# A change to a kernel

A Trainium2 kernel in raw Bass. Each change is traced through the code before it is run; then its result is given, and at the end why.

## The inputs

From the reference program:

~~~python
kernel_name = 'mk_macaron_d2_jaxref_r8_5f0de3'
~~~

The reference program's inputs, by name, type and shape:

~~~text
L0_attn_tokens: float32 [4, 512, 128]
L0_attn_norm_w: float32 [128]
L0_attn_Wq: float32 [128, 1024]
L0_attn_Wkv: float32 [128, 2048]
L0_attn_Wout: float32 [1024, 128]
L0_attn_Wg: float32 [128, 16]
L0_ffn_W1: float32 [512, 128]
L0_ffn_b1: float32 [512]
L0_ffn_W2: float32 [128, 512]
L0_ffn_b2: float32 [128]
L1_attn_ln_gamma: float32 [128]
L1_attn_ln_beta: float32 [128]
L1_attn_w_qkv: float32 [3072, 128]
L1_attn_w_out: float32 [128, 1024]
L1_attn_b_out: float32 [128]
L1_ffn_Wg: float32 [128, 8]
L1_ffn_bg: float32 [8]
L1_ffn_W1: float32 [8, 128, 512]
L1_ffn_W2: float32 [8, 512, 128]
L1_ffn_W3: float32 [8, 128, 512]
~~~

## The kernel

This version passes the check below. Parts that the changes do not touch are left out, as marked.

~~~python
import math
from contextlib import ExitStack
import concourse.bass as bass
from concourse import mybir
from concourse.bass import ds
F32 = mybir.dt.float32
F16 = mybir.dt.float16
BF16 = mybir.dt.bfloat16
I32 = mybir.dt.int32
U32 = mybir.dt.uint32
ALU = mybir.AluOpType
ACT = mybir.ActivationFunctionType
AX = mybir.AxisListType
PHASES = ("ffn", "attn0", "ffn", "moe", "attn1", "moe")
def macaron_block(nc: bass.Bass, ins, out, phases):
    tokens = ins["L0_attn_tokens"]
    NB, SEQ, D = tokens.shape
    P = 128
    TOK = NB * SEQ
    NT = TOK // P
    TPB = SEQ // P
    CH = 512
    NCH = TOK // CH
    TPC = CH // P
    INNER = ins["L0_attn_Wq"].shape[1]
    HEADS = ins["L0_attn_Wg"].shape[1]
    DH = INNER // HEADS
    PAIRS = HEADS // 2
    ITEMS = NB * PAIRS
    DFF = ins["L0_ffn_W1"].shape[0]
    FB = DFF // P
    EXPERTS, _, H = ins["L1_ffn_W1"].shape
    HB = H // P
    TOPK = 2
    ETILES = (TOPK * TOK + EXPERTS * (P - 1)) // P
    W_UP = 64.0
    LN_EPS = 1e-5
    RMS_EPS = 2.0 ** -23
    Q_UP = W_UP * DH ** -0.5
    EXP_LIFT = 4.0
    NEG = -1e30
    assert (P, CH, 2 * DH, TPC, TPB, HB) == (128, 512, 128, 4, 4, 4) and D == P
    ctx = ExitStack()
    with ctx:
        def sb(name, shape, dt):
            return ctx.enter_context(nc.sbuf_tensor(name, shape, dt))
        def sem(name):
            return ctx.enter_context(nc.semaphore(name))
        X = sb("X", [P, NT, D], F32)
        XN = sb("XN", [P, NT, D], F32)
        XTh = sb("XTh", [P, TOK], F16)
        XTl = sb("XTl", [P, TOK], F16)
        T32 = sb("T32", [P, CH], F32)
        ident = sb("ident", [P, P], F32)
        identh = sb("identh", [P, P], F16)
        identb = sb("identb", [P, P], BF16)
        mask_qk = sb("mask_qk", [P, CH], F32)
        mask_kq = sb("mask_kq", [P, P], BF16)
        ones32 = sb("ones32", [P, P], F32)
        onesh = sb("onesh", [P, P], F16)
        sel = sb("sel", [P, P], F16)
        before = sb("before", [P, P], F16)
        neghalf = sb("neghalf", [P, NT], F32)
        bst = sb("bst", [P, NT, 6], F32)
        mv = sb("mv", [P, NT, 2], F32)
        rstd = sb("rstd", [P, NT], F32)
        pw = sb("pw", [P, 4, NT], F32)
        b1c = sb("b1c", [P, FB], F32)
        b2h = sb("b2h", [P, D], F32)
        bout = sb("bout", [P, D], F32)
        normw = sb("normw", [P, 1], F32)
        gamma = sb("gamma", [P, 1], F32)
        beta = sb("beta", [P, 1], F32)
        bgate = sb("bgate", [P, EXPERTS], F32)
        F1 = sb("F1", [P, FB, P], F16)
        F2 = sb("F2", [P, FB, D], F16)
        fsm = sb("fsm", [P, 2, 4], F32)
        WQh = sb("WQh", [P, INNER], F16)
        WQl = sb("WQl", [P, INNER], F16)
# ... lines 80 to 101 left out
        ARENA = 19712
        GRING = 3
        arena = sb("arena", [P, ARENA], F32)
        used = [0]
        def carve(shape, dt):
            size = math.prod(shape)
            words = size if dt in (F32, I32, U32) else size // 2
            at = used[0]
            used[0] += words
            assert used[0] <= ARENA, used[0]
            v = arena[:, at:at + words]
            if dt != F32:
                v = v.bitcast(dt)
            names = "abcdef"[:len(shape)]
            if len(shape) > 1:
                v = v.rearrange(f"p ({' '.join(names)}) -> p {' '.join(names)}",
                                **{c: s for c, s in zip(names, shape)})
            return v
        h32 = carve([2, CH], F32)
        HH = carve([2, FB, CH], F16)
        HL = carve([2, FB, CH], F16)
        used[0] = 0
        RING = 4
        QKh = carve([RING, 2, CH], F16)
        QKl = carve([RING, 2, CH], F16)
        VH = carve([RING, TPB, 2, DH + 2], F16)
        VL = carve([RING, TPB, 2, DH], F16)
        PCOLS = 1280
        P32 = carve([2, PCOLS], F32)
        PH = carve([2, 2, PCOLS], F16)
        PL = carve([2, 2, PCOLS], F16)
        NM = carve([2, CH], F16)
        MX = carve([TPB, 2, DH], F16)
        O32 = carve([TPB, 2, DH], F32)
        OTh = carve([CH], F16)
        OTl = carve([CH], F16)
        osc = carve([2, 2, TPB], F32)
        masked = carve([2, CH], F32)
        MX_DONE = (0, 2, 6, 8)
        used[0] = 0
        XSs = carve([NT, TOPK, 2, D], F16)
        XSt = carve([ETILES, 2 * D], F16)
        Gy = XSs.rearrange("p a b c d -> p (a b c d)").bitcast(F32)
        used[0] = NT * TOPK * D + ETILES * D
        logits = carve([NT, EXPERTS], F32)
        top8 = carve([NT, 8], F32)
        idx8 = carve([NT, 8], U32)
        idxf = carve([TOPK, NT], F32)
        hot = carve([TOPK, NT, EXPERTS], F32)
        hoth = carve([NT, EXPERTS], F16)
        prod = carve([TOPK, NT, EXPERTS], F32)
        wts = carve([4, NT], F32)
        posf = carve([TOPK, NT], F32)
# ... lines 155 to 163 left out
        SA = carve([2, H], F32)
        G32 = carve([2, H], F32)
        GH = carve([GRING, HB, P], F16)
        GL = carve([GRING, HB, P], F16)
        YS = carve([2, D], F32)
        ps = ctx.enter_context(nc.psum_tensor("ps", [P, 8, CH], F32))
        x_sorted = nc.dram_tensor("x_sorted", (ETILES * P, 2 * D), F16).ap()
        y_sorted = nc.dram_tensor("y_sorted", (ETILES * P, D), F32).ap()
# ... lines 172 to 179 left out
        s_pool_step = sem("pool_step")
# ... lines 181 to 213 left out
        s_nm_ps = sem("nm_ps")
        s_nm_sb = sem("nm_sb")
        s_st_ps = sem("st_ps")
        s_ex_p = sem("ex_p")
# ... lines 218 to 246 left out
        def stored(m, parity):
            return m * ((ETILES + 1 - parity) // 2)
        def stepper(eng, chain):
            n = [0]
            def step(ins):
                n[0] += 1
                ins.then_inc(chain, 1)
                eng.wait_ge(chain, n[0])
            return step
        plan = []
        seen = {"norm": 0, "ffn": 0, "attn": 0, "moe": 0}
# ... lines 258 to 284 left out
        NPIECE = len(pieces)
        def stage_as(i):
            src, cols = pieces[i][0], pieces[i][1]
            s = stage[:, i % 2, 0:cols]
            if len(src.shape) == 3:
                return s.rearrange("p (a b) -> p a b", a=src.shape[1])
            if len(src.shape) == 4:
                return s.rearrange("p (a b c) -> p a b c", a=src.shape[1], b=src.shape[2])
            return s
        LAGS = (0, 1, 2, 3, 4)
        def items(t):
            return tuple(t - lag if 0 <= t - lag < ITEMS else None for lag in LAGS)
        def seq_of(j):
            return j // PAIRS
        def run_items(body):
            for t in range(ITEMS + LAGS[-1]):
                body(t)
        MAX_UNITS = (((3, 0),), ((2, 0), (0, 3 * P)), ((1, 0),))
        EXP_UNITS = (((0, 0),), ((1, 0), (3, 3 * P)), ((2, 0),))
        UNIT_AT = (0, CH, 2 * CH)
        UNIT_W = (CH, CH, 2 * P)
        KEY_AT = {k: UNIT_AT[u] + at for u, unit in enumerate(EXP_UNITS) for k, at in unit}
        TLAGS = (0, 1, 3)
        def run_tiles(m, stages):
            for t in range(ETILES + TLAGS[-1]):
                for f, lag in zip(stages, TLAGS):
                    if f is not None and 0 <= t - lag < ETILES:
                        f(t - lag, ETILES * m + t - lag)
        def second_weights(i):
            bank = ps[:, 4 + i % 2, :]
            if i < 6:
                h_, l_, up = ((WQh, WQl, Q_UP), (WKh, WKl, W_UP), (WVh, WVl, W_UP))[i // 2]
                c = CH * (i % 2)
                return h_[:, c:c + CH], l_[:, c:c + CH], bank, up
            c = 4 * (i - 6)
            return WOh[:, c:c + 4], WOl[:, c:c + 4], bank.rearrange("p (c n) -> p c n", c=4), W_UP
# ... lines 321 to 349 left out
                    sp.wait_ge(s_xs_sent, 16 * TOPK * NT * (m + 1))
                    sp.wait_ge(s_zero_in, 16)
                    sp.dma_start(XSt, x_sorted.rearrange("(t p) d -> p t d", p=P)).then_inc(s_xs_in, 16)
                    base = ETILES * m
                    for t in range(ETILES):
                        sp.wait_ge(s_y_sb, base + t + 1)
                        sp.dma_start(y_sorted[t * P:(t + 1) * P, :], YS[:, t % 2, :]).then_inc(s_y_out[t % 2], 16)
            sp.wait_ge(s_x_done, len(plan))
            sp.dma_start(out.rearrange("b (t p) d -> p (b t) d", p=P), X[:]).then_inc(s_out_done, 16)
            sp.wait_ge(s_out_done, 16)
        @block.gpsimd
        def _(pool):
            g = nc.gpsimd
            step = stepper(pool, s_pool_step)
            g.memset(ones32[:], 1.0)
            g.memset(onesh[:], 1.0)
            step(g.memset(sel[:], 0.0))
            step(g.memset(sel[0:1], 1.0))
            step(g.memset(sel[DH:DH + 1], 1.0))
            g.memset(neghalf[:], -0.5)
            g.memset(mask_qk[:], 0.0)
            step(g.memset(mask_kq[:], 0.0))
            g.affine_select(out=ident[:], in_=ones32[:], pattern=[[-1, P]], compare_op=ALU.is_equal, fill=0.0,
                            base=0, channel_multiplier=1)
            g.affine_select(out=before[:], in_=onesh[:], pattern=[[1, P]], compare_op=ALU.is_gt, fill=0.0,
                            base=0, channel_multiplier=-1)
            g.affine_select(out=mask_qk[:, CH - P:CH], in_=mask_qk[:, CH - P:CH], pattern=[[-1, P]],
                            compare_op=ALU.is_ge, fill=NEG, base=0, channel_multiplier=1)
            step(g.affine_select(out=mask_kq[:], in_=mask_kq[:], pattern=[[1, P]], compare_op=ALU.is_ge, fill=NEG,
                                 base=0, channel_multiplier=-1))
            g.tensor_copy(identh[:], ident[:])
            g.iota(iota_e[:], pattern=[[0, NT], [1, EXPERTS]], base=0, channel_multiplier=0,
                   allow_small_or_imprecise_dtypes=True)
            g.iota(iota_t[:], pattern=[[1, ETILES], [0, EXPERTS]], base=0, channel_multiplier=0,
                   allow_small_or_imprecise_dtypes=True)
            step(g.memset(upto[:], 1.0))
            g.affine_select(out=upto[:], in_=upto[:], pattern=[[1, EXPERTS], [-1, EXPERTS]], compare_op=ALU.is_ge,
                            fill=0.0, base=0, channel_multiplier=0)
            step(g.tensor_copy(identb[:], ident[:]))
            pool.wait_ge(s_small_in, 16 * 7)
            step(g.tensor_scalar(b2h[:], b2h[:], 0.5, None, ALU.mult))
            g.tensor_scalar(small[:, 4:5], b2h[:, 0:1], 0.0, None, ALU.mult).then_inc(s_const_pool, 1)
            if "moe" in phases:
                zeros = XTh[:, 0:2 * D]
                step(g.memset(zeros, 0.0))
                g.dma_start(x_sorted.rearrange("(t p) d -> p t d", p=P),
                            zeros.unsqueeze(1).broadcast_to([P, ETILES, 2 * D])).then_inc(s_zero_in, 16)
                pool.wait_ge(s_zero_in, 16)
            def norm(n, twice_normed):
                pool.wait_ge(s_ln_mv, n + 1)
                var = mv[:, :, 1]
                step(g.tensor_scalar(pw[:, 0, :], var, LN_EPS, None, ALU.add))
                if twice_normed is None:
                    g.tensor_tensor(rstd[:], pw[:, 0, :], neghalf[:], ALU.pow).then_inc(s_ln_rstd, 1)
                    return
                step(g.tensor_tensor(pw[:, 1, :], pw[:, 0, :], neghalf[:], ALU.pow))
                step(g.tensor_tensor(pw[:, 2, :], pw[:, 1, :], pw[:, 1, :], ALU.mult))
                step(g.tensor_tensor(pw[:, 3, :], pw[:, 2, :], var, ALU.mult))
                step(g.tensor_scalar(pw[:, 3, :], pw[:, 3, :], twice_normed, None, ALU.add))
                step(g.tensor_tensor(pw[:, 2, :], pw[:, 3, :], neghalf[:], ALU.pow))
                g.tensor_tensor(rstd[:], pw[:, 1, :], pw[:, 2, :], ALU.mult).then_inc(s_ln_rstd, 1)
            based = [0]
            def add_to_x(row, n):
                pool.wait_ge(s_ln_xn, NCH * (n + 1))
                g.tensor_tensor(X[:], X[:], row.unsqueeze(1).broadcast_to([P, NT, D]), ALU.add
                                ).then_inc(s_x_based, 1)
                based[0] += 1
                pool.wait_ge(s_x_based, based[0])
            def ffn(n, f):
                add_to_x(b2h[:], n)
                for u in range(NCH * FB):
                    c = u // FB
                    pool.wait_ge(s_h_relu, NCH * FB * f + u + 1)
                    if c >= 2:
                        pool.wait_ge(s_dn_ps, NCH * f + c - 1)
                    g.tensor_copy(HH[:, c % 2, u % FB, :], h32[:, u % 2, :]).then_inc(s_h_hi, 1)
            def attention(n, a, second):
                if second:
                    add_to_x(bout[:], n)
                pool.wait_ge(s_ln_lo, NCH * (n + 1))
                base = a * ITEMS
                g.memset(MX, 0.0)
                g.memset(VH, 1.0).then_inc(s_att_set, 1)
                def body(t):
                    p, m, s, v, o = items(t)
                    if s is None:
                        return
                    j = base + s
                    b = s & 1
                    for u in range(3):
                        cols = slice(UNIT_AT[u], UNIT_AT[u] + UNIT_W[u])
                        if u == 0:
                            pool.wait_ge(s_ph_act, j + 1)
                        else:
                            pool.wait_ge(s_ex_p, 3 * j + u + 1)
                            g.tensor_copy(PH[:, b, :, cols], P32[:, :, cols]).then_inc(s_ph_pool, 1)
                            pool.wait_ge(s_ph_pool, 2 * j + u)
                        g.tensor_tensor(PL[:, b, :, cols], P32[:, :, cols], PH[:, b, :, cols], ALU.subtract
                                        ).then_inc(s_pl, 1)
                run_items(body)
            def moe(n, m):
                for j in range(TOPK):
                    for t in range(NT):
                        if j == 0 and t == 0:
                            pool.wait_ge(s_r_pos, m + 1)
                            pool.wait_ge(s_zero_in, 16)
# ... lines 456 to 476 left out
        def _(act):
            a_ = nc.scalar
            for i, (src, cols, view, hi, lo, up) in enumerate(pieces):
                act.wait_ge(s_w_in[i % 2], 16 * (i // 2 + 1))
                a_.activation(hi, view(stage[:, i % 2, 0:cols]), ACT.Copy, scale=up).then_inc(s_w_hi, 1)
            def norm(n, mode):
                for c in range(NCH):
                    act.wait_ge(s_ln_tp, NCH * n + c + 1)
                    o = XTh[:, c * CH:(c + 1) * CH]
                    if mode == "plain":
                        ins_ = a_.activation(o, ps[:, c % 2, :], ACT.Copy)
                    elif mode == "scaled":
                        ins_ = a_.activation(o, ps[:, c % 2, :], ACT.Copy, scale=normw[:])
                    else:
                        ins_ = a_.activation(o, ps[:, c % 2, :], ACT.Identity, scale=gamma[:], bias=beta[:])
                    ins_.then_inc(s_ln_hi, 1)
            def ffn(n, f):
                for u in range(NCH * FB):
                    act.wait_ge(s_up_ps, NCH * FB * f + u + 1)
                    if u >= 2:
                        act.wait_ge(s_h_lo, NCH * FB * f + u - 1)
                    a_.activation(h32[:, u % 2, :], ps[:, 2 + u % 2, :], ACT.Relu,
                                  bias=b1c[:, u % FB:u % FB + 1]).then_inc(s_h_relu, 1)
            def attention(n, a, second):
                base = a * ITEMS
                if second:
                    for i in range(8):
                        act.wait_ge(s_w_tp, i + 1)
                        hi, lo, src, up = second_weights(i)
                        a_.activation(hi, src, ACT.Copy, scale=up).then_inc(s_w_hi, 1)
                else:
                    act.wait_ge(s_g_ps, 1)
                    a_.activation(gates[:].rearrange("p a b -> p (a b)"), ps[:, 2, 0:NT * HEADS], ACT.Exp,
                                  scale=-1.0 / W_UP).then_inc(s_g_exp, 1)
                act.wait_ge(s_att_set, a + 1)
                def body(t):
                    p, m, s, v, o = items(t)
                    def exps(u):
                        j = base + s
                        act.wait_ge(s_st_ps, 3 * j + u + 1)
                        if s >= 1:
                            act.wait_ge(s_pl, 3 * j - 3 + u + 1)
                        a_.activation(P32[:, :, UNIT_AT[u]:UNIT_AT[u] + UNIT_W[u]], ps[:, 4:6, 0:UNIT_W[u]], ACT.Exp
                                      ).then_inc(s_ex_p, 1)
                    def p_high():
                        j = base + s
                        act.wait_ge(s_ex_p, 3 * j + 1)
                        if s >= 2:
                            act.wait_ge(s_av_ps, j - 1)
                        a_.activation(PH[:, s & 1, :, 0:CH], P32[:, :, 0:CH], ACT.Copy).then_inc(s_ph_act, 1)
                    def qk_high():
                        j = base + p
                        act.wait_ge(s_qk_ps, j + 1)
                        if p >= RING:
                            act.wait_ge(s_st_ps, 3 * (j - RING) + 3)
                        a_.activation(QKh[:, p % RING], ps[:, 0:2, :], ACT.Copy, scale=1.0 / W_UP).then_inc(s_qk_hi, 1)
                    def turned_high():
                        j = base + o
                        act.wait_ge(s_ot_ps, j + 1)
                        if o >= 1:
                            act.wait_ge(s_op_ps, j)
                        a_.activation(OTh, ps[:, 7, :], ACT.Copy).then_inc(s_oth_sb, 1)
                    def v_high():
                        j = base + p
                        act.wait_ge(s_v_ps, j + 1)
                        if p >= RING:
                            act.wait_ge(s_av_ps, j - RING + 1)
                        a_.activation(VH[:, p % RING, :, :, 0:DH],
                                      ps[:, 0, :].rearrange("p (a b c) -> p a b c", a=TPB, b=2), ACT.Copy,
                                      scale=1.0 / W_UP).then_inc(s_v_hi, 1)
                    def minus_max():
                        j = base + m
                        act.wait_ge(s_nm_ps, j + 1)
                        if m >= 2:
                            act.wait_ge(s_st_ps, 3 * (j - 2) + 3)
                        a_.activation(NM[:, m & 1], ps[:, 2, :], ACT.Copy, scale=-1.0, bias=EXP_LIFT
                                      ).then_inc(s_nm_sb, 1)
                    if s is not None:
                        exps(0)
                    if p is not None:
                        qk_high()
                    if o is not None:
                        turned_high()
                    if s is not None:
                        exps(1)
                        p_high()
                    if p is not None:
                        v_high()
                    if s is not None:
                        exps(2)
                    if m is not None:
                        minus_max()
                run_items(body)
            def moe(n, m):
                act.wait_ge(s_r_exp, 2 * m + 1)
                a_.activation(wts[:, 1, :], wts[:, 0, :], ACT.Exp).then_inc(s_r_exp, 1)
                def transposed(t, w):
                    act.wait_ge(s_t_ps, w + 1)
                    if t >= 2:
                        act.wait_ge(s_ab_ps, w - 1)
                    a_.activation(XTt[:, t % 2], ps[:, 0, 0:2 * P].rearrange("p (a b) -> p a b", a=2), ACT.Copy
                                  ).then_inc(s_t_sb, 1)
                def gate(t, w):
                    act.wait_ge(s_ab_ps, w + 1)
                    if t >= 2:
                        act.wait_ge(s_g32_rdy, w - 1)
                    a_.activation(SA[:, t % 2, :], ps[:, 1 + t % 2, :], ACT.Silu, scale=1.0 / W_UP).then_inc(s_a_sb, 1)
                run_tiles(m, (transposed, gate, None))
            for ph, n in plan:
# ... lines 586 to 593 left out
        def _(dve):
            v_ = nc.vector
            step = stepper(dve, s_dve_step)
            if "ffn" in phases:
# ... lines 598 to 602 left out
                for k in range(2):
                    step(v_.tensor_scalar(fsm[:, k, 1:2], ps[:, 0, k:k + 1], 1.0 / (DFF * D), 1e-5, ALU.mult, ALU.add))
                    step(v_.tensor_scalar(fsm[:, k, 2:3], fsm[:, k, 1:2], 0.5, None, ALU.mult))
                    step(v_.tensor_scalar(fsm[:, k, 3:4], fsm[:, k, 1:2], -0.5, None, ALU.mult))
                    w = XN[:, FB * k:FB * (k + 1), :]
                    low = XN[:, 2 * FB + FB * k:2 * FB + FB * (k + 1), :]
# ... lines 609 to 614 left out
            for i, (src, cols, view, hi, lo, up) in enumerate(pieces):
                dve.wait_ge(s_w_hi, i + 1)
                v_.scalar_tensor_tensor(lo, view(stage[:, i % 2, 0:cols]), up, hi, ALU.mult, ALU.subtract
                                        ).then_inc(s_w_lo, 1)
            def norm(n, mode):
# ... lines 620 to 630 left out
                for t in range(NT):
                    ins_ = v_.tensor_scalar(XN[:, t, :], X[:, t, :], mv[:, t, 0:1], rstd[:, t:t + 1],
                                            ALU.subtract, ALU.mult)
                    if t % TPC == TPC - 1:
                        ins_.then_inc(s_ln_xn, 1)
                for c in range(NCH):
                    dve.wait_ge(s_ln_hi, NCH * n + c + 1)
                    h = XTh[:, c * CH:(c + 1) * CH]
                    l = XTl[:, c * CH:(c + 1) * CH]
                    src = ps[:, c % 2, :]
                    if mode == "plain":
                        ins_ = v_.tensor_tensor(l, src, h, ALU.subtract)
                    elif mode == "scaled":
                        ins_ = v_.scalar_tensor_tensor(l, src, normw[:], h, ALU.mult, ALU.subtract)
                    else:
                        if c:
                            dve.wait_ge(s_ln_lo, NCH * n + c)
                        step(v_.tensor_scalar(T32[:], src, gamma[:], beta[:], ALU.mult, ALU.add))
                        ins_ = v_.tensor_tensor(l, T32[:], h, ALU.subtract)
                    ins_.then_inc(s_ln_lo, 1)
            def ffn(n, f, np_):
                def x_add(c):
                    dve.wait_ge(s_dn_ps, NCH * f + c + 1)
                    xs = X[:, TPC * c:TPC * (c + 1), :]
                    ins_ = v_.scalar_tensor_tensor(xs, ps[:, 4 + c % 2, :].rearrange("p (t d) -> p t d", t=TPC), 0.5,
                                                   xs, ALU.mult, ALU.add)
                    ins_.then_inc(s_x_att, 1)
# ... lines 658 to 666 left out
            def attention(n, a, second, xa, np_, fb):
                base = a * ITEMS
                if second:
                    dve.wait_ge(s_x_based, np_)
                    for i in range(8):
                        dve.wait_ge(s_w_hi, NPIECE + i + 1)
                        hi, lo, src, up = second_weights(i)
                        v_.scalar_tensor_tensor(lo, src, up, hi, ALU.mult, ALU.subtract).then_inc(s_w_lo, 1)
                else:
                    dve.wait_ge(s_g_exp, 1)
                    step(v_.tensor_scalar(gates[:], gates[:], 1.0, None, ALU.add))
                dve.wait_ge(s_att_set, a + 1)
                def body(t):
                    p, m, s, v, o = items(t)
                    def maxima(u):
# ... lines 682 to 686 left out
                        for i, at in MAX_UNITS[u]:
                            w = P * (i + 1)
                            for x in range(2):
                                n_ += 1
                                if n_ >= 3:
                                    dve.wait_ge(s_mx_red, n_ - 2)
                                v_.tensor_tensor_reduce(masked[:, x, 0:w], ps[:, 2 + x, at:at + w],
                                                        mask_qk[:, CH - w:CH], 1.0, NEG, ALU.add, ALU.max,
                                                        accum_out=MX[:, i, x, 0:1]).then_inc(s_mx_red, 1)
                    def qk_low():
                        j, r = base + p, p % RING
                        dve.wait_ge(s_qk_hi, j + 1)
                        v_.scalar_tensor_tensor(QKl[:, r], ps[:, 0:2, :], 1.0 / W_UP, QKh[:, r], ALU.mult, ALU.subtract
                                                ).then_inc(s_qk_lo, 1)
                    def turned_low():
                        dve.wait_ge(s_oth_sb, base + o + 1)
                        v_.tensor_tensor(OTl, ps[:, 7, :], OTh, ALU.subtract).then_inc(s_otl_sb, 1)
                    def v_low():
                        r = p % RING
                        dve.wait_ge(s_v_hi, base + p + 1)
                        v_.scalar_tensor_tensor(VL[:, r].rearrange("p a b c -> p (a b) c"),
                                                ps[:, 0, :].rearrange("p (a c) -> p a c", a=2 * TPB), 1.0 / W_UP,
                                                VH[:, r].rearrange("p a b c -> p (a b) c")[:, :, 0:DH],
                                                ALU.mult, ALU.subtract
                                                ).then_inc(s_v_lo, 1)
                    def evacuate():
# ... lines 713 to 716 left out
                        if not second:
                            q = seq_of(v) * TPB
                            h = (v % PAIRS) * 2
                            v_.tensor_tensor(osc[:, 0], den, gates[:, q:q + TPB, h:h + 2].rearrange("p a x -> p x a"),
                                             ALU.mult).then_inc(s_o_f, 1)
                            dve.wait_ge(s_o_f, fb + 2 * v + 1)
                            den = osc[:, 0]
# ... lines 724 to 730 left out
                    def add_out():
                        dve.wait_ge(s_op_ps, base + o + 1)
                        dve.wait_ge(s_x_att, xa + o)
                        q = seq_of(o) * TPB
                        xs = X[:, q:q + TPB, :]
                        v_.scalar_tensor_tensor(xs, ps[:, 1, :].rearrange("p (t d) -> p t d", t=TPB), 1.0 / W_UP, xs,
                                                ALU.mult, ALU.add).then_inc(s_x_att, 1)
                    if m is not None:
                        maxima(0)
# ... lines 740 to 753 left out
            def moe(n, m):
# ... lines 755 to 822 left out
                def result(t, w):
                    k = t % 2
                    dve.wait_ge(s_y_ps, w + 1)
                    if t >= 2:
                        dve.wait_ge(s_y_out[k], (t // 2) * 16 + 16 * stored(m, k))
                    v_.tensor_scalar(YS[:, k, :], ps[:, 5 + k, 0:D], 0.5 / W_UP, None, ALU.mult).then_inc(s_y_sb, 1)
                run_tiles(m, (None, product, result))
                dve.wait_ge(s_xs_sent, 16 * TOPK * NT * (m + 1))
# ... lines 831 to 856 left out
        def _(pe):
            mm = nc.tensor.matmul
            pe.wait_ge(s_const_pool, 1)
            if "ffn" in phases:
# ... lines 861 to 864 left out
                for k in range(2):
                    pe.wait_ge(s_f_tern, k + 1)
                    for c in range(FB):
                        ins_ = nc.tensor.transpose(ps[:, 1 + k, c * P:(c + 1) * P], XN[:, FB * k + c, :], ident[:])
                    ins_.then_inc(s_f_tp, 1)
                pe.wait_ge(s_f_got, 2)
            def norm(n):
                for c in range(NCH):
                    pe.wait_ge(s_ln_xn, NCH * n + c + 1)
                    if c >= 2:
                        pe.wait_ge(s_ln_lo, NCH * n + c - 1)
                    for i in range(TPC):
                        ins_ = nc.tensor.transpose(ps[:, c % 2, i * P:(i + 1) * P], XN[:, TPC * c + i, :], ident[:])
                    ins_.then_inc(s_ln_tp, 1)
            def split_mm(dst, sh, sl, mh, ml, inc=None):
                mm(dst, sh, mh, start=True, stop=False)
                mm(dst, sh, ml, start=False, stop=False)
                ins_ = mm(dst, sl, mh, start=False, stop=True)
                if inc is not None:
                    ins_.then_inc(inc, 1)
                return ins_
            def ffn(n, f):
                def down(c):
                    pe.wait_ge(s_h_lo, NCH * FB * f + FB * (c + 1))
                    for i in range(TPC):
                        for k in range(FB):
                            for part in (HH, HL):
                                ins_ = mm(ps[:, 4 + c % 2, i * D:(i + 1) * D], part[:, c % 2, k, i * P:(i + 1) * P],
                                          F2[:, k, :], start=(k == 0 and part is HH), stop=(k == FB - 1 and part is HL))
                    ins_.then_inc(s_dn_ps, 1)
                for c in range(NCH):
                    pe.wait_ge(s_ln_lo, NCH * n + c + 1)
                    for k in range(FB):
                        u = FB * c + k
                        if u >= 2:
                            pe.wait_ge(s_h_relu, NCH * FB * f + u - 1)
                        mm(ps[:, 2 + u % 2, :], F1[:, k, :], XTh[:, c * CH:(c + 1) * CH], start=True, stop=False)
                        mm(ps[:, 2 + u % 2, :], F1[:, k, :], XTl[:, c * CH:(c + 1) * CH], start=False, stop=True
                           ).then_inc(s_up_ps, 1)
                    if c >= 1:
                        down(c - 1)
                down(NCH - 1)
            def attention(n, a, second, xa):
                base = a * ITEMS
                pe.wait_ge(s_ln_lo, NCH * (n + 1))
                if second:
                    for i in range(8):
# ... lines 912 to 918 left out
                        for b in range(4):
# ... lines 920 to 924 left out
                            else:
                                src = stage[:, 0, (c - 24) * P:(c - 23) * P]
                            ins_ = nc.tensor.transpose(ps[:, 4 + i % 2, b * P:(b + 1) * P], src, ident[:])
                        ins_.then_inc(s_w_tp, 1)
                    pe.wait_ge(s_w_lo, NPIECE + 8)
                else:
                    pe.wait_ge(s_w_lo, NPIECE)
                    for t in range(NT):
                        tok = slice(t * P, (t + 1) * P)
                        split_mm(ps[:, 2, t * HEADS:(t + 1) * HEADS], XTh[:, tok], XTl[:, tok], WGh[:], WGl[:],
                                 s_g_ps if t == NT - 1 else None)
                    pe.wait_ge(s_g_exp, 1)
                pe.wait_ge(s_att_set, a + 1)
                def body(t):
                    p, m, s, v, o = items(t)
                    def project_qk():
                        j = base + p
                        if p >= 1:
                            pe.wait_ge(s_v_lo, j)
                        if p >= LAGS[-1] + 1:
                            pe.wait_ge(s_x_att, xa + p - LAGS[-1])
                        hp = slice((p % PAIRS) * P, (p % PAIRS + 1) * P)
                        seq = slice(seq_of(p) * SEQ, (seq_of(p) + 1) * SEQ)
                        split_mm(ps[:, 0, :], WQh[:, hp], WQl[:, hp], XTh[:, seq], XTl[:, seq])
                        split_mm(ps[:, 1, :], WKh[:, hp], WKl[:, hp], XTh[:, seq], XTl[:, seq], s_qk_ps)
                    def project_v():
                        pe.wait_ge(s_qk_lo, base + p + 1)
                        hp = slice((p % PAIRS) * P, (p % PAIRS + 1) * P)
                        for i in range(TPB):
                            k = seq_of(p) * SEQ + i * P
                            tok = slice(k, k + P)
                            split_mm(ps[:, 0, i * P:(i + 1) * P], XTh[:, tok], XTl[:, tok], WVh[:, hp], WVl[:, hp],
                                     s_v_ps if i == TPB - 1 else None)
                    def maxima(u):
                        j, r = base + m, m % RING
                        if u == 0:
                            pe.wait_ge(s_qk_hi, j + 1)
                            if m >= 1:
                                pe.wait_ge(s_nm_sb, j)
                        else:
                            pe.wait_ge(s_mx_red, 8 * j + MX_DONE[u])
                        for n_, (i, at) in enumerate(MAX_UNITS[u]):
                            for x in range(2):
                                rows = slice(x * DH, (x + 1) * DH)
                                ins_ = mm(ps[:, 2 + x, at:at + (i + 1) * P], QKh[rows, r, 0, i * P:(i + 1) * P],
                                          QKh[rows, r, 1, 0:(i + 1) * P], start=(n_ == 0),
                                          stop=(n_ == len(MAX_UNITS[u]) - 1))
                        ins_.then_inc(s_mx_ps, 1)
                    def max_rows():
                        pe.wait_ge(s_mx_red, 8 * (base + m) + 8)
                        for i in range(TPB):
                            ins_ = mm(ps[:, 2, i * P:(i + 1) * P], MX[:, i].rearrange("p x d -> p (x d)"), identh[:],
                                      start=True, stop=True)
                        ins_.then_inc(s_nm_ps, 1)
                    def scores(u):
                        j, r = base + s, s % RING
                        if u == 0:
                            pe.wait_ge(s_nm_sb, j + 1)
                            pe.wait_ge(s_qk_lo, j + 1)
                        if u or s >= 1:
                            pe.wait_ge(s_ex_p, 3 * j + u)
                        for n_, (k, at) in enumerate(EXP_UNITS[u]):
                            w = SEQ - k * P
                            blk = slice(k * P, (k + 1) * P)
                            for part in range(4):
                                for x in range(2):
                                    rows = slice(x * DH, (x + 1) * DH)
                                    if part == 3:
                                        keys, queries = sel[rows], NM[rows, s & 1, k * P:SEQ]
                                    else:
                                        keys = (QKl if part == 1 else QKh)[rows, r, 1, blk]
                                        queries = (QKl if part == 2 else QKh)[rows, r, 0, k * P:SEQ]
                                    mm(ps[:, 4 + x, at:at + w], keys, queries, start=(n_ == 0 and part == 0),
                                       stop=False)
                    def score_masks(u):
                        for n_, (k, at) in enumerate(EXP_UNITS[u]):
                            for x in range(2):
                                ins_ = mm(ps[:, 4 + x, at:at + P], identb[:], mask_kq[:], start=False,
                                          stop=(n_ == len(EXP_UNITS[u]) - 1))
                        ins_.then_inc(s_st_ps, 1)
                    def outputs(x):
                        j, r, b = base + v, v % RING, v & 1
                        if x == 0:
                            pe.wait_ge(s_pl, 3 * j + 3)
                            if v >= 1:
                                pe.wait_ge(s_o_ev, j)
                        elif v >= 1:
                            pe.wait_ge(s_otl_sb, j)
                        for i in range(TPB):
                            c = i * (DH + 1)
                            for k in range(i + 1):
                                at = KEY_AT[k] + (i - k) * P
                                ph_, pl_ = PH[:, b, x, at:at + P], PL[:, b, x, at:at + P]
                                mm(ps[:, 6 + x, c:c + DH + 1], ph_, VH[:, r, k, x, 0:DH + 1], start=(k == 0), stop=False)
                                mm(ps[:, 6 + x, c:c + DH], ph_, VL[:, r, k, x, :], start=False, stop=False)
                                ins_ = mm(ps[:, 6 + x, c:c + DH + 1], pl_, VH[:, r, k, x, 0:DH + 1], start=False,
                                          stop=(k == i))
                        if x == 1:
                            ins_.then_inc(s_av_ps, 1)
                    def turn_outputs():
                        pe.wait_ge(s_o_ev, base + o + 1)
                        for i in range(TPB):
                            ins_ = nc.tensor.transpose(ps[:, 7, i * P:(i + 1) * P],
                                                       O32[:, i].rearrange("p x d -> p (x d)"), ident[:])
                        ins_.then_inc(s_ot_ps, 1)
                    def project_out():
                        pe.wait_ge(s_otl_sb, base + o + 1)
                        if p is not None:
                            pe.wait_ge(s_qk_lo, base + p + 1)
                        elif o >= 1:
                            pe.wait_ge(s_x_att, xa + o)
                        for i in range(TPB):
                            blk = slice(i * P, (i + 1) * P)
                            split_mm(ps[:, 1, i * D:(i + 1) * D], OTh[:, blk], OTl[:, blk],
                                     WOh[:, o % PAIRS], WOl[:, o % PAIRS], s_op_ps if i == TPB - 1 else None)
                    if s is not None:
                        scores(0)
# ... lines 1042 to 1072 left out
            def moe(n, m):
                pe.wait_ge(s_ln_lo, NCH * (n + 1))
                pe.wait_ge(s_w_lo, NPIECE)
                for t in range(NT):
                    tok = slice(t * P, (t + 1) * P)
                    split_mm(ps[:, 2, t * EXPERTS:(t + 1) * EXPERTS], XTh[:, tok], XTl[:, tok], RGh[:], RGl[:],
                             s_r_ps if t == NT - 1 else None)
                pe.wait_ge(s_r_hot, 2 * m + 1)
                mm(ps[:, 3, 0:NT * EXPERTS], before[:], hoth.rearrange("p t e -> p (t e)"), start=True, stop=False)
                for t in range(NT - 1):
                    mm(ps[:, 3, (t + 1) * EXPERTS:NT * EXPERTS].rearrange("p (t e) -> p t e", e=EXPERTS), onesh[:],
                       hoth[:, t, :].unsqueeze(1).broadcast_to([P, NT - 1 - t, EXPERTS]), start=False,
                       stop=(t == NT - 2))
                for t in range(NT):
                    ins_ = mm(ps[:, 4, 0:EXPERTS], onesh[:], hoth[:, t, :], start=(t == 0), stop=(t == NT - 1))
                ins_.then_inc(s_r_rank, 1)
                pe.wait_ge(s_r_hot, 2 * m + 2)
                pe.wait_ge(s_xs_in, 16 * (m + 1))
                offsets = []
                def load_offsets(t):
                    _, at = nc.values_load_multi_w_load_instructions(
                        tile_ei[0:1, t:min(t + 8, ETILES)], engines=(mybir.EngineType.PE,), min_val=0,
                        max_val=(EXPERTS - 1) * H,
                        skip_runtime_bounds_check_because="VectorE clamps the expert to the last one before it scales")
                    offsets.extend(at)
                load_offsets(0)
                def turned(t, w):
                    if t >= 1:
                        pe.wait_ge(s_t_sb, w)
                    for part in range(2):
                        ins_ = mm(ps[:, 0, part * P:(part + 1) * P], XSt[:, t, part * D:(part + 1) * D], identh[:],
                                  start=True, stop=True)
                    ins_.then_inc(s_t_ps, 1)
# ... lines 1106 to 1143 left out
def kernel(**inputs):
# ... lines 1145 to 1150 left out
    for name, a in inputs.items():
        a = _np.ascontiguousarray(a)
        arrays[f"in_{name}"] = a
        args[name] = nc.dram_tensor(f"in_{name}", a.shape, _mybir.dt.from_np(a.dtype), kind="ExternalInput").ap()
    shape = inputs["L0_attn_tokens"].shape
    out = nc.dram_tensor("out_x", shape, _mybir.dt.float32, kind="ExternalOutput").ap()
# ... lines 1157 to 1159 left out
~~~

## The check

Each version is built for the chip and then run in the instruction-level simulator with its race detector on. The run must end, and the outputs must be finite and agree with the reference within bounds. A version can fail by a data race, a semaphore race, a deadlock, NaN or inf, wrong values, a read of memory that it has not written, or a refusal by the build. The simulator fills memory that was never written with NaN and refuses most reads of bytes that still belong to an earlier tile.

## Change 1, to the kernel above

~~~diff
--- before.py
+++ after.py
@@ -39,6 +39,7 @@
     Q_UP = W_UP * DH ** -0.5
     EXP_LIFT = 4.0
     NEG = -1e30
+    MASK_UP = 60000.0
     assert (P, CH, 2 * DH, TPC, TPB, HB) == (128, 512, 128, 4, 4, 4) and D == P
     ctx = ExitStack()
     with ctx:
@@ -53,9 +54,9 @@
         T32 = sb("T32", [P, CH], F32)
         ident = sb("ident", [P, P], F32)
         identh = sb("identh", [P, P], F16)
-        identb = sb("identb", [P, P], BF16)
         mask_qk = sb("mask_qk", [P, CH], F32)
-        mask_kq = sb("mask_kq", [P, P], BF16)
+        mask_rows = sb("mask_rows", [P, 2, P], F16)
+        mask_keys = sb("mask_keys", [P, 2, P], F16)
         ones32 = sb("ones32", [P, P], F32)
         onesh = sb("onesh", [P, P], F16)
         sel = sb("sel", [P, P], F16)
@@ -130,7 +131,7 @@
         P32 = carve([2, PCOLS], F32)
         PH = carve([2, 2, PCOLS], F16)
         PL = carve([2, 2, PCOLS], F16)
-        NM = carve([2, CH], F16)
+        NM = carve([2, 2, CH], F16)
         MX = carve([TPB, 2, DH], F16)
         O32 = carve([TPB, 2, DH], F32)
         OTh = carve([CH], F16)
@@ -368,16 +369,25 @@
             step(g.memset(sel[DH:DH + 1], 1.0))
             g.memset(neghalf[:], -0.5)
             g.memset(mask_qk[:], 0.0)
-            step(g.memset(mask_kq[:], 0.0))
+            step(g.memset(mask_rows[:], 0.0))
             g.affine_select(out=ident[:], in_=ones32[:], pattern=[[-1, P]], compare_op=ALU.is_equal, fill=0.0,
                             base=0, channel_multiplier=1)
             g.affine_select(out=before[:], in_=onesh[:], pattern=[[1, P]], compare_op=ALU.is_gt, fill=0.0,
                             base=0, channel_multiplier=-1)
-            g.affine_select(out=mask_qk[:, CH - P:CH], in_=mask_qk[:, CH - P:CH], pattern=[[-1, P]],
-                            compare_op=ALU.is_ge, fill=NEG, base=0, channel_multiplier=1)
-            step(g.affine_select(out=mask_kq[:], in_=mask_kq[:], pattern=[[1, P]], compare_op=ALU.is_ge, fill=NEG,
-                                 base=0, channel_multiplier=-1))
-            g.tensor_copy(identh[:], ident[:])
+            step(g.affine_select(out=mask_qk[:, CH - P:CH], in_=mask_qk[:, CH - P:CH], pattern=[[-1, P]],
+                                 compare_op=ALU.is_ge, fill=NEG, base=0, channel_multiplier=1))
+            step(g.tensor_copy(identh[:], ident[:]))
+            g.affine_select(out=mask_rows[:, 0, :], in_=mask_rows[:, 0, :], pattern=[[1, P]], compare_op=ALU.is_ge,
+                            fill=-MASK_UP, base=0, channel_multiplier=-1)
+            step(g.affine_select(out=mask_rows[0:DH, 1, :], in_=mask_rows[0:DH, 1, :], pattern=[[1, P]],
+                                 compare_op=ALU.is_ge, fill=-MASK_UP, base=-1, channel_multiplier=-1))
+            step(g.tensor_copy(mask_rows[DH:P, 1, :], mask_rows[DH:P, 0, :]))
+            step(g.tensor_scalar(mask_keys[:, 0, :], identh[:], MASK_UP, None, ALU.mult))
+            step(g.tensor_scalar(mask_keys[DH:P, 1, :], identh[DH:P, :], MASK_UP, None, ALU.mult))
+            step(g.tensor_scalar(mask_keys[0:DH, 1, 0:1], identh[0:DH, 0:1], 0.0, None, ALU.mult))
+            step(g.tensor_scalar(mask_keys[0:DH, 1, 1:P], identh[0:DH, 0:P - 1], MASK_UP, None, ALU.mult))
+            step(g.memset(mask_keys[0:1, 0, :], 1.0))
+            step(g.memset(mask_keys[DH:DH + 1, 1, :], 1.0))
             g.iota(iota_e[:], pattern=[[0, NT], [1, EXPERTS]], base=0, channel_multiplier=0,
                    allow_small_or_imprecise_dtypes=True)
             g.iota(iota_t[:], pattern=[[1, ETILES], [0, EXPERTS]], base=0, channel_multiplier=0,
@@ -385,7 +395,6 @@
             step(g.memset(upto[:], 1.0))
             g.affine_select(out=upto[:], in_=upto[:], pattern=[[1, EXPERTS], [-1, EXPERTS]], compare_op=ALU.is_ge,
                             fill=0.0, base=0, channel_multiplier=0)
-            step(g.tensor_copy(identb[:], ident[:]))
             pool.wait_ge(s_small_in, 16 * 7)
             step(g.tensor_scalar(b2h[:], b2h[:], 0.5, None, ALU.mult))
             g.tensor_scalar(small[:, 4:5], b2h[:, 0:1], 0.0, None, ALU.mult).then_inc(s_const_pool, 1)
@@ -429,6 +438,9 @@
                 pool.wait_ge(s_ln_lo, NCH * (n + 1))
                 base = a * ITEMS
                 g.memset(MX, 0.0)
+                for i in range(TPB):
+                    for b in range(2):
+                        g.tensor_copy(NM[:, :, b, i * P:(i + 1) * P], mask_rows[:])
                 g.memset(VH, 1.0).then_inc(s_att_set, 1)
                 def body(t):
                     p, m, s, v, o = items(t)
@@ -549,8 +561,10 @@
                         act.wait_ge(s_nm_ps, j + 1)
                         if m >= 2:
                             act.wait_ge(s_st_ps, 3 * (j - 2) + 3)
-                        a_.activation(NM[:, m & 1], ps[:, 2, :], ACT.Copy, scale=-1.0, bias=EXP_LIFT
-                                      ).then_inc(s_nm_sb, 1)
+                        for x in range(2):
+                            row = slice(x * DH, x * DH + 1)
+                            a_.activation(NM[row, x, m & 1], ps[row, 2, :], ACT.Copy, scale=-1.0, bias=EXP_LIFT
+                                          ).then_inc(s_nm_sb, 1)
                     if s is not None:
                         exps(0)
                     if p is not None:
@@ -960,7 +974,7 @@
                         if u == 0:
                             pe.wait_ge(s_qk_hi, j + 1)
                             if m >= 1:
-                                pe.wait_ge(s_nm_sb, j)
+                                pe.wait_ge(s_nm_sb, 2 * j)
                         else:
                             pe.wait_ge(s_mx_red, 8 * j + MX_DONE[u])
                         for n_, (i, at) in enumerate(MAX_UNITS[u]):
@@ -979,7 +993,7 @@
                     def scores(u):
                         j, r = base + s, s % RING
                         if u == 0:
-                            pe.wait_ge(s_nm_sb, j + 1)
+                            pe.wait_ge(s_nm_sb, 2 * (j + 1))
                             pe.wait_ge(s_qk_lo, j + 1)
                         if u or s >= 1:
                             pe.wait_ge(s_ex_p, 3 * j + u)
@@ -987,19 +1001,24 @@
                             w = SEQ - k * P
                             blk = slice(k * P, (k + 1) * P)
                             for part in range(4):
+                                if part == 3 and w == P:
+                                    continue
                                 for x in range(2):
                                     rows = slice(x * DH, (x + 1) * DH)
+                                    first = at
                                     if part == 3:
-                                        keys, queries = sel[rows], NM[rows, s & 1, k * P:SEQ]
+                                        keys, queries = sel[rows], NM[rows, x, s & 1, (k + 1) * P:SEQ]
+                                        first = at + P
                                     else:
                                         keys = (QKl if part == 1 else QKh)[rows, r, 1, blk]
                                         queries = (QKl if part == 2 else QKh)[rows, r, 0, k * P:SEQ]
-                                    mm(ps[:, 4 + x, at:at + w], keys, queries, start=(n_ == 0 and part == 0),
+                                    mm(ps[:, 4 + x, first:at + w], keys, queries, start=(n_ == 0 and part == 0),
                                        stop=False)
                     def score_masks(u):
                         for n_, (k, at) in enumerate(EXP_UNITS[u]):
                             for x in range(2):
-                                ins_ = mm(ps[:, 4 + x, at:at + P], identb[:], mask_kq[:], start=False,
+                                ins_ = mm(ps[:, 4 + x, at:at + P], mask_keys[:, x, :],
+                                          NM[:, x, (base + s) & 1, k * P:(k + 1) * P], start=False,
                                           stop=(n_ == len(EXP_UNITS[u]) - 1))
                         ins_.then_inc(s_st_ps, 1)
                     def outputs(x):
~~~

### Trace

1. Hunks in order.
- `MASK_UP = 60000.0` is added; it is below the fp16 maximum, 65504.
- `identb` and `mask_kq` are dropped; `mask_rows` and `mask_keys`, [P, 2, P] F16, are added.
- `NM` grows from [2, CH] to [2, 2, CH] F16 in `arena`, indexed [head x, buffer b, column].
- Pool set-up: the `mask_rows` memset, two selects and a copy, four scalings and two memsets of `mask_keys`, with steps on `s_pool_step` moved.
- The copy into `identb` is removed.
- Pool `attention`: eight copies of `mask_rows` into `NM`, placed between `g.memset(MX, 0.0)` and the `VH` memset that increments `s_att_set`.
- ACT `minus_max`: two single-row activations from bank 2 into `NM[row, x, m & 1]`, two increments of `s_nm_sb`.
- PE waits on `s_nm_sb` are doubled.
- PE `scores`: part 3 skips the diagonal block. `score_masks` multiplies `mask_keys` by `NM` into banks 4 and 5.

Partly left out: attention, body, down, evacuate, ffn, kernel, maxima, moe, norm, product.

2. Does the arena still fit? Words for the attention layout:
- QKh 2048, QKl 2048, VH 4·4·2·66/2 = 1056, VL 1024.
- P32 2560, PH 2560, PL 2560, NM now 1024.
- MX 256, O32 512, OTh 256, OTl 256, osc 16, masked 1024.

The sum is 17200 words, 68800 bytes, against 19712 words, 78848 bytes. The assert holds. The new constants add 1024 bytes per partition and remove 512.

3. Is the Pool set-up ordered?
- `mask_rows` memset is stepped, and both selects follow it.
- `ident` is written unstepped. The stepped `mask_qk` select comes before `tensor_copy(identh, ident)`, which is itself stepped before `mask_keys` reads `identh`.
- The select on `mask_rows[:, 0, :]` carries no increment. The next select touches `[0:DH, 1, :]`, disjoint bytes, and is stepped before the copy reads `mask_rows[DH:P, 0, :]`.
- That read is on the same partitions as the write. The Trainium skill, "GPSIMD Engine Reference", says core k serves partitions 16k to 16k+15 and starts the next instruction after its share, so the same core wrote those bytes two instructions earlier, with a wait between.
- Every `mask_keys` write is stepped. Starts are partitions 0 and 64, as with `sel`.
- The removed `identb` step sat after the `upto` select; `step(g.tensor_scalar(b2h...))` still follows before `s_const_pool`.

All of `mask_keys` is written: `[:, 0]` whole, `[DH:P, 1]` whole, `[0:DH, 1]` as column 0 plus columns 1 to 127.

4. Are the mask values right? The output is out[key, q] = Σ_p mask_keys[p, x, key] · NM[p, x, b, q].
- Head 0: row 0 of the keys is all 1.0 and meets `NM` row 0, which is −max + 4. Row p ≥ 1 selects key p and meets −60000 where q − p < 0. Key 0 needs no mask.
- Head 1: row 64 is all 1.0 and meets −max + 4. Rows 65 to 127 select keys 65 to 127. Rows p < 64 hold `identh[p, key − 1]`, which selects key p + 1, keys 1 to 64.
- The pattern for those rows keeps q − p − 1 ≥ 0, so it masks q < p + 1, which is the key.

The product is −3.6e9 in fp32, finite, and Exp gives 0. Unmasked entries add 60000 · 0.

5. Is −max still added once per column? For key block k, `at:at + P` are the queries of block k and get it through `score_masks` from `NM[..., k*P:(k+1)*P]`. Part 3 covers `at + P:at + w` with queries `(k + 1) * P:SEQ`, width w − P on both sides.
- k = 0: 128:512. k = 1: 128:384. k = 2: 128:256. k = 3: w = 128, skipped.
- `sel[rows]` picks row 0 or 64; the other rows hold finite mask values times 0.
- `start` stays at n_ = 0, part 0, and `stop` stays in `score_masks`.

`(base + s) & 1` against `m & 1` agrees if `base` is even. `second_weights` splits Wq into two pieces of CH, so INNER = 1024, DH = 64, HEADS = 16, PAIRS = 8. ITEMS is a multiple of 8 and the parity matches.

6. Do the `s_nm_sb` counts hold? Each item adds 2, from ACT alone.
- `scores(0)` for j = 0 waits for 2, for j = 5 for 12, for the last for 2·(base + ITEMS).
- `maxima(0)` for m = 1, a = 0 waits for 2: both reads of bank 2 by item 0 are done.
- In the second attention the count starts at 2·ITEMS = 2·base.

No wait lands on an odd value. `s_st_ps >= 3 * (j - 2) + 3` still guards reuse of the buffer, and that increment rides on the last `score_masks` matmul, now the last reader of `NM`. The two activations write different partitions and different x halves.

7. Are the new Pool copies ordered against earlier users of those arena words? `NM` now spans words 13856 to 14880. `MX` and `VH` memsets follow `pool.wait_ge(s_ln_lo, NCH * (n + 1))`, and the copies sit behind the same wait. That wait follows the norm of this phase, which reads the `X` completed by the phase before. The FFN layout ends at 1024 + 2·(FB·512) words; FB = 4 follows from `s_f_tp` filling FB·P columns of one bank at most, so it ends by 5120. The MoE users of that range finish before their `X` update in lines left out. The copies are disjoint from each other, from `MX` at 14880 and from `VH`. Shapes are [P, 2, 128] on both sides.

8. Are the copies ordered before their readers and before ACT overwrites rows 0 and 64? The copies carry no increment; `s_att_set` rides on `g.memset(VH, 1.0)`, issued after them. ACT and PE both run `wait_ge(s_att_set, a + 1)` before the body.
- The Trainium skill, "GPSIMD Engine Reference", says an instruction completes when all eight cores are done and their writes have landed, and each core begins an instruction after finishing its share of the previous one.
- The `VH` memset spans all 128 partitions, so every core has passed the eight copies when the increment fires.

ACT's first write and PE's first read therefore come after the fill. All four [x, b] quarters are filled for i = 0 to 3, so `score_masks` reads no unwritten byte of `NM`. The fill is repeated per attention, after MoE has reused the arena.

9. Are the operands legal? `score_masks` now has F16 on both sides, K = 128, N = 128, writing PSUM. ACT reads one PSUM partition at 0 or 64 and writes SBUF on the same partition. Pool touches SBUF only. The old mask matmuls were also 128-row writes to banks 4 and 5, and head x keeps bank 4 + x for its 64-row tile.

10. No fault is certain. The riskiest new access is the unsignalled Pool fill of `NM`, overwritten by ACT and read by PE; `g.memset(VH, 1.0).then_inc(s_att_set, 1)` with the waits on `s_att_set` closes it. Next is the read of `mask_rows[DH:P, 0, :]`, closed by the step on the second select. Values, counts and space agree, so the version is expected to pass.

Verdict before the run: it passes the check (chance of passing: 80 in 100).

### Result

The version passed the check. It also gave the right result on a Trainium2 chip.

## Why change 1 passed

A near version failed with a data race:

~~~text
RaceCondition: Serialization hazard (Pool instruction with Q7 core 4 reading SBUF partitions 64-79 then Pool instruction with Q7 core 0 reading SBUF partitions 64-79): the earlier instruction is Pool instruction #21 and engine Pool is only synchronized with Pool instructions through #20 when the current instruction issues; two Q7 cores both reading, or both writing, the same 16 SBUF partitions at the same time can corrupt data and hang the Pool engine (seen on trn2 hardware). Make the Pool engine wait for the earlier instruction's completion before it issues the current one.
Earlier instruction:
[cut]
~~~

From that version to this one:

~~~diff
--- before.py
+++ after.py
@@ -383,5 +383,5 @@
                                  compare_op=ALU.is_ge, fill=-MASK_UP, base=-1, channel_multiplier=-1))
             step(g.tensor_copy(mask_rows[DH:P, 1, :], mask_rows[DH:P, 0, :]))
-            g.tensor_scalar(mask_keys[:, 0, :], identh[:], MASK_UP, None, ALU.mult)
+            step(g.tensor_scalar(mask_keys[:, 0, :], identh[:], MASK_UP, None, ALU.mult))
             step(g.tensor_scalar(mask_keys[DH:P, 1, :], identh[DH:P, :], MASK_UP, None, ALU.mult))
             step(g.tensor_scalar(mask_keys[0:DH, 1, 0:1], identh[0:DH, 0:1], 0.0, None, ALU.mult))
~~~

The set-up of `mask_keys` was the weak place. `g.tensor_scalar(mask_keys[:, 0, :], identh[:], ...)` reads `identh` on all 128 partitions, and the next Pool instruction reads `identh[DH:P, :]`, starting at partition 64. The `step(...)` around the first makes Pool wait for its completion before issuing the second.

The near version lacks only that `step`. Its message reports core 4 and then core 0 reading partitions 64-79, with instruction #21 not yet waited for. The message shown does not name the pair; these two scalings are the likely one, core 4 serving the full-width read and core 0 the read that starts at 64.

The deciding rule comes from the message: two Q7 cores must not both read, or both write, the same 16 partitions at once, so disjoint outputs are no protection.

The unstepped select on `mask_rows[:, 0, :]` is followed by one on `mask_rows[0:DH, 1, :]`; both start at partition 0, which is likely why that pair is accepted. The near version on a chip: not run.

The trace in hindsight. The forecast was right. Step 3 decided it with "Every `mask_keys` write is stepped", but never tested the shared reads of `identh` that this step separates; step 10 ranked the `NM` fill riskiest.

Step 3 is false by the message in "the same core wrote those bytes two instructions earlier": partitions 64-79 go to core 4 in a full-width instruction and likely to core 0 in one starting at 64. The step on the second select protects that copy, as step 10 says.

Step 7 rested on left-out MoE lines. The pass settles that ordering and the unsignalled `NM` fill of step 8 for the checker; the chip run gave the right result.

To carry over. When a change adds neighbouring Pool instructions with different start partitions (0 and 64) whose partitions overlap, check for a completion wait between them, even where both only read and their outputs are disjoint.
